# Windowed cross-attention block with residual, row normalisation and 4-bit quantised feed-forward

A Trainium2 kernel in raw Bass, and a series of changes to it. Each change is traced through the code, then its result is given.

The kernel handles 32 batches in 8 steps of 4, and `run_steps` gives PE, ACT, DVE and Pool the same software pipeline of 8 slots per step, with the steps in the middle placed in a `Fori` loop. Within a step PE computes window scores into three PSUM banks, ACT exponentiates, Pool sums and normalises, DVE takes maxima and inverts, ACT and DVE split the probabilities into fp16 parts, and PE multiplies by the values. The output projection, residual, second normalisation and feed-forward of a step run in slots 5 to 7 of the next step, while the query, key and value projections for the step ahead run in slots 0 to 6. SP loads the inputs and stores `x1`. Order between engines, and between dependent instructions on one engine, comes from counting semaphores; after the setup, most thresholds are computed from the step number by `Step.after` and `Step.before`.

## The inputs

The reference program's inputs, by name, type and shape:

~~~text
x: float32 [32, 64, 512]
ctx_4096: float32 [32, 64, 512]
L0_xattn_Wq: float32 [64, 64]
L0_xattn_bq: float32 [64]
L0_xattn_Wk: float32 [64, 64]
L0_xattn_bk: float32 [64]
L0_xattn_Wv: float32 [64, 64]
L0_xattn_bv: float32 [64]
L0_xattn_Wo: float32 [64, 64]
L0_xattn_bo: float32 [64]
L0_ffn_qweight: int32 [64, 512]
L0_ffn_qzeros: int32 [4, 64]
L0_ffn_scales: float16 [4, 512]
L0_ffn_g_idx: int32 [512]
L0_ffn_bias: float16 [512]
~~~

## The kernel

This version passes the check below.

~~~python
from contextlib import ExitStack
import concourse.bass as bass
from concourse import mybir
F32 = mybir.dt.float32
BF16 = mybir.dt.bfloat16
F16 = mybir.dt.float16
I32 = mybir.dt.int32
ALU = mybir.AluOpType
ACT = mybir.ActivationFunctionType
AX = mybir.AxisListType
P = 128
B, C, T = 32, 64, 512
H, WIN = 8, 16
HD = C // H
PAIRS = 2
NB = 2 * PAIRS
STEPS = B // NB
QB = 16
KB = 32
NU = T // QB
LEFT = WIN // 2
TP = (NU - 1) * QB + KB
OCT = 8
NQ = NU // 4
SLOTS = 8
GROUPS, IN_F, OUT_F = 4, 512, 512
NIB = 8
KC = IN_F // P
EPS = 1e-5
MASKED = -1e30
T_LAG, AV_LAG = 4, 5
S_BANKS = 3
LEVELS = 5
LAST_ON_BANK = {0: 6, 1: 7, 2: 5}
class Step:
    def __init__(self, i, k):
        self.i, self.k = i, k
        self.par = k % 2
    def after(self, per, event=0):
        return self.i * (2 * per) + (self.k * per + event + 1)
    def before(self, per):
        return self.i * (2 * per) + self.k * per
    def shift(self, d):
        return Step(self.i, self.k + d)
def run_steps(eng, step):
    step(Step(0, 0), False, True, True)
    with eng.Fori(0, (STEPS - 2) // 2) as i:
        step(Step(i, 1), True, True, True)
        step(Step(i, 2), True, True, True)
    step(Step(0, STEPS - 1), True, True, False)
    step(Step(0, STEPS), True, False, False)
def build(nc, x, ctx_in, wq, bq, wk, bk, wv, bv, wo, bo, qweight, qzeros, scales, g_idx, bias, out):
    x_v = x.rearrange("(n q b) c t -> n (b c) q t", q=PAIRS, b=2)
    ctx_v = ctx_in.rearrange("(n q b) c t -> n (b c) q t", q=PAIRS, b=2)
    out_v = out.rearrange("(n q b) c t -> n (b c) q t", q=PAIRS, b=2)
    with ExitStack() as es:
        def sb(name, shape, dt=F32):
            return es.enter_context(nc.sbuf_tensor(name, shape, dt))
        def ps(name):
            return es.enter_context(nc.psum_tensor(name, [P, 512], F32))
        def sem(name):
            return es.enter_context(nc.semaphore(name))
        x_sb = sb("x_sb", [P, PAIRS, T])
        c_sb = sb("c_sb", [P, PAIRS, T])
        stats = sb("stats", [P, PAIRS, 6])
        mean_var = sb("mean_var", [P, PAIRS, 2])
        rstd = sb("rstd", [P, PAIRS])
        xn = sb("xn", [P, PAIRS, T])
        q32 = sb("q32", [P, T])
        k32 = sb("k32", [P, T])
        q_parts = sb("q_parts", [P, 2, PAIRS, T], F16)
        k_parts = [sb(f"k_parts{i}", [P, 2, PAIRS, TP], F16) for i in range(2)]
        q_diag = [sb(f"q_diag{i}", [P, 2 * PAIRS * NU, H, QB], F16) for i in range(2)]
        v32 = sb("v32", [P, 2, TP])
        vt32 = sb("vt32", [P, 2 * NU * KB])
        v_parts = sb("v_parts", [P, 2, 2 * NU * KB], F16)
        v_diag = sb("v_diag", [P, 2 * 2, NU, NB, KB], F16)
        row_max = sb("row_max", [P, S_BANKS, 16], BF16)
        probs = sb("probs", [P, NU // OCT, OCT, NB, KB])
        tree = sb("tree", [P, 16, 30])
        row_sum = sb("row_sum", [P, 2, 16])
        inv_sum = sb("inv_sum", [P, 2, 16])
        pt = sb("pt", [P, 2, 2, 4, P], F16)
        own = sb("own", [P, 512])
        att = sb("att", [P, NQ, 2, 64])
        xr_sb = sb("xr_sb", [P, PAIRS, T])
        x1 = sb("x1", [P, PAIRS, T])
        stats2 = sb("stats2", [P, PAIRS, 6])
        mean_var2 = sb("mean_var2", [P, PAIRS, 2])
        rstd2 = sb("rstd2", [P, PAIRS])
        minus_half = sb("minus_half", [P, PAIRS])
        eps = sb("eps", [P, PAIRS])
        gate = sb("gate", [P, 1])
        x2 = sb("x2", [P, PAIRS, T])
        x2_parts = sb("x2_parts", [P, PAIRS, 2, T], F16)
        x2t = sb("x2t", [P, PAIRS, 2 * KC * P], F16)
        ff16 = sb("ff16", [P, T], F16)
        ffb = sb("ffb", [P, T], F16)
        wq_t = sb("wq_t", [P, P])
        wk_t = sb("wk_t", [P, P])
        wv_t = sb("wv_t", [P, P])
        wo_t = sb("wo_t", [P, 4, P])
        bq_sb = sb("bq_sb", [P, 1])
        bk_sb = sb("bk_sb", [P, 1])
        bv_sb = sb("bv_sb", [P, 2])
        bo_sb = sb("bo_sb", [P, 1])
        bias_sb = sb("bias_sb", [P, OUT_F], F16)
        ident = sb("ident", [P, P])
        ident16 = sb("ident16", [P, P], F16)
        minus_ident = sb("minus_ident", [P, P], BF16)
        row_pick = sb("row_pick", [P, P], BF16)
        window = sb("window", [P, 16, KB], BF16)
        head_of_row = sb("head_of_row", [P, H])
        head_of_col = sb("head_of_col", [P, 4])
        batch_of_row = sb("batch_of_row", [P, NB])
        w_ffn = sb("w_ffn", [P, KC, OUT_F], F16)
        scratch = v_diag[:, :, :, :, :].rearrange("p a u b c -> p (a u b c)")
        early = probs[:, :, :, :, :].rearrange("p o u b w -> p (o u b w)")
        wq_in, wk_in, wv_in = (early[:, n * P:(n + 1) * P] for n in range(3))
        wo_in = early[:, 4 * P:8 * P].rearrange("p (n c) -> p n c", c=P)
        def carve(at, n, dt):
            size = {I32: 2, F32: 2, F16: 1}[dt]
            return scratch[:, at:at + n * size].bitcast(dt)
        part_i = carve(0, 4, I32)
        part_f = carve(8, 4, F32)
        col_i = carve(16, P, I32)
        col_f = carve(16 + 256, P, F32)
        t_i = carve(16 + 512, P, I32)
        t_f = carve(16 + 768, P, F32)
        lo_f = carve(16 + 1024, KB, F32)
        hi_f = carve(16 + 1088, KB, F32)
        shift_i = carve(16 + 1152, 2, I32)
        word_i = carve(2048, KC * OUT_F, I32)
        nib_i = carve(2048 + 4096, KC * OUT_F, I32)
        z_in = carve(2048 + 8192, OUT_F // NIB, I32)
        z_i = carve(2048 + 8192 + 128, OUT_F, I32)
        g_i = carve(2048 + 9216 + 256, IN_F, I32)
        g_f = carve(2048 + 10240 + 256, IN_F, F32)
        gneg_f = carve(2048 + 11264 + 256, IN_F, F32)
        q4_in = q_diag[1][:, :, :, :].rearrange("p a b c -> p (a b c)")
        nib_f = q4_in[:, 0:2 * KC * OUT_F].bitcast(F32)
        lev_h = q4_in[:, 4096:4096 + KC * OUT_F]
        z_h = q4_in[:, 8192:8192 + OUT_F]
        s_h = q4_in[:, 8704:8704 + OUT_F]
        hot_h = q4_in[:, 9216:9216 + IN_F]
        ps_s = [ps(f"ps_s{i}") for i in range(S_BANKS)]
        ps_t = [ps(f"ps_t{i}") for i in range(2)]
        ps_o = ps("ps_o")
        ps_m = [ps(f"ps_m{i}") for i in range(2)]
        setup_loaded = sem("setup_loaded")
        setup_zeroed = sem("setup_zeroed")
        iotas = sem("iotas")
        consts = sem("consts")
        setup_pe = sem("setup_pe")
        wt_copied = sem("wt_copied")
        x_in = sem("x_in")
        c_in = sem("c_in")
        xr_in = sem("xr_in")
        stored = [sem(f"stored{i}") for i in range(PAIRS)]
        half_ready = sem("half_ready")
        x_stats = sem("x_stats")
        x_var = sem("x_var")
        x_rstd = sem("x_rstd")
        x1_stats = sem("x1_stats")
        x1_var = sem("x1_var")
        x1_rstd = sem("x1_rstd")
        xn_ready = sem("xn_ready")
        q_done = sem("q_done")
        k_done = sem("k_done")
        v_done = sem("v_done")
        q_out = sem("q_out")
        k_out = sem("k_out")
        v_out = sem("v_out")
        q_rest = sem("q_rest")
        k_rest = sem("k_rest")
        q_diag_ready = sem("q_diag_ready")
        vt_ready = sem("vt_ready")
        v_main = sem("v_main")
        v_rest = sem("v_rest")
        v_diag_ready = sem("v_diag_ready")
        scored = sem("scored")
        maxed = sem("maxed")
        shifted = sem("shifted")
        exped = sem("exped")
        summing = sem("summing")
        inverted = sem("inverted")
        normed = sem("normed")
        turned = sem("turned")
        p_main = sem("p_main")
        p_rest = sem("p_rest")
        valued = sem("valued")
        owned = sem("owned")
        att_ready = sem("att_ready")
        wo_done = sem("wo_done")
        x1_ready = sem("x1_ready")
        x2_ready = sem("x2_ready")
        x2_main = sem("x2_main")
        x2_rest = sem("x2_rest")
        ft_done = sem("ft_done")
        ft_out = sem("ft_out")
        ff_done = sem("ff_done")
        ff_out = sem("ff_out")
        ffb_ready = sem("ffb_ready")
        out_ready = sem("out_ready")
        N_LOADS = 2 * (2 + 2 + 4) + 6 + 2 * NB + 1 + KC + 3
        def x_row(at, view):
            if isinstance(at.i, int):
                return view[2 * at.i + at.k]
            return view[bass.ds(at.i * 2 + at.k, 1), :, :, :].rearrange("n p q t -> (n p) q t")
        def bank_of_probs(k):
            return probs[:, k // 2, :, k % 2:NB:2, :]
        block = es.enter_context(nc.Block())
        @block.sync
        def _(sp):
            def load(at):
                if at.k > 0:
                    sp.wait_ge(xn_ready, at.before(2))
                sp.dma_start(x_sb[:, :, :], x_row(at, x_v)).then_inc(x_in, 16)
                if at.k > 0:
                    sp.wait_ge(k_done, at.before(2))
                    sp.wait_ge(v_done, at.before(2))
                sp.dma_start(c_sb[:, :, :], x_row(at, ctx_v)).then_inc(c_in, 16)
            def load_residual(at):
                sp.wait_ge(x1_ready, at.before(2))
                sp.dma_start(xr_sb[:, :, :], x_row(at, x_v)).then_inc(xr_in, 16)
            def store(at):
                for pr in range(PAIRS):
                    sp.wait_ge(out_ready, at.after(2, pr))
                    sp.dma_start(x_row(at, out_v)[:, pr, :], x1[:, pr, :]).then_inc(stored[pr], 16)
            load(Step(0, 0))
            sp.wait_ge(setup_zeroed, 4)
            for b in range(2):
                r = slice(b * C, (b + 1) * C)
                sp.dma_start(wq_in[r, r], wq).then_inc(setup_loaded, 16)
                sp.dma_start(wk_in[r, r], wk).then_inc(setup_loaded, 16)
                for half in range(2):
                    rows = slice(half * 64 + b * 32, half * 64 + b * 32 + 32)
                    sp.dma_start(wv_in[rows, r], wv[half * 32:half * 32 + 32, :]).then_inc(setup_loaded, 16)
                    for pr in range(PAIRS):
                        cols = slice((2 * pr + b) * 32, (2 * pr + b) * 32 + 32)
                        sp.dma_start(wo_in[r, 2 * pr + half, cols],
                                     wo[:, half * 32:half * 32 + 32]).then_inc(setup_loaded, 16)
            for b in range(2):
                r = slice(b * C, (b + 1) * C)
                sp.dma_start(bq_sb[r, :], bq.unsqueeze(1)).then_inc(setup_loaded, 16)
                sp.dma_start(bk_sb[r, :], bk.unsqueeze(1)).then_inc(setup_loaded, 16)
                sp.dma_start(bo_sb[r, :], bo.unsqueeze(1)).then_inc(setup_loaded, 16)
            for b in range(NB):
                for half in range(2):
                    sp.dma_start(bv_sb[b * 32:b * 32 + 32, half:half + 1],
                                 bv[half * 32:half * 32 + 32].unsqueeze(1)).then_inc(setup_loaded, 16)
            sp.dma_start(bias_sb[:, :], bias.unsqueeze(0).broadcast_to([P, OUT_F])).then_inc(setup_loaded, 16)
            for c in range(KC):
                words = qweight[c * 16:(c + 1) * 16, :].unsqueeze(1).broadcast_to([16, NIB, OUT_F])
                sp.dma_start(word_i[:, c * OUT_F:(c + 1) * OUT_F], words).then_inc(setup_loaded, 16)
            sp.dma_start(z_in[0:GROUPS, :], qzeros).then_inc(setup_loaded, 16)
            sp.dma_start(s_h[0:GROUPS, :], scales).then_inc(setup_loaded, 16)
            sp.dma_start(g_i[0:GROUPS, :], g_idx.unsqueeze(0).broadcast_to([GROUPS, IN_F])).then_inc(setup_loaded, 16)
            load(Step(0, 1))
            load(Step(0, 2))
            load_residual(Step(0, 0))
            with sp.Fori(0, (STEPS - 4) // 2) as i:
                for k in (3, 4):
                    load(Step(i, k))
                    load_residual(Step(i, k - 2))
                    store(Step(i, k - 3))
            load(Step(0, STEPS - 1))
            load_residual(Step(0, STEPS - 3))
            store(Step(0, STEPS - 4))
            load_residual(Step(0, STEPS - 2))
            store(Step(0, STEPS - 3))
            load_residual(Step(0, STEPS - 1))
            store(Step(0, STEPS - 2))
            store(Step(0, STEPS - 1))
            for pr in range(PAIRS):
                sp.wait_ge(stored[pr], 16 * STEPS)
        @block.gpsimd
        def _(pool):
            for tile in (wq_in, wk_in, wv_in):
                pool.memset(tile[:, :], 0.0).then_inc(setup_zeroed, 1)
            pool.memset(wo_in[:, :, :], 0.0).then_inc(setup_zeroed, 1)
            pool.iota(part_i[:, 0:1], pattern=[[0, 1]], base=0, channel_multiplier=1).then_inc(iotas, 1)
            pool.iota(col_i[:, :], pattern=[[1, P]], base=0, channel_multiplier=0).then_inc(iotas, 1)
            pool.iota(t_i[:, :], pattern=[[0, H], [1, QB]], base=0, channel_multiplier=0).then_inc(iotas, 1)
            pool.memset(minus_half[:, :], -0.5).then_inc(half_ready, 1)
            pool.memset(eps[:, :], EPS).then_inc(half_ready, 1)
            pool.wait_ge(half_ready, 2)
            def root(at, mv, var_done, rs, rs_done):
                pool.wait_ge(var_done, at.after(2, 1))
                pool.tensor_tensor(rs[:, :], mv[:, :, 1], eps[:, :], ALU.add).then_inc(rs_done, 1)
                pool.wait_ge(rs_done, at.after(2, 0))
                pool.tensor_tensor(rs[:, :], rs[:, :], minus_half[:, :], ALU.pow).then_inc(rs_done, 1)
            def rest_of_pair(at, pr):
                pool.wait_ge(q_out, at.after(2, pr))
                if pr == 0:
                    pool.wait_ge(q_diag_ready, at.before(1))
                pool.tensor_tensor(q_parts[:, 1, pr, :], q32[:, :], q_parts[:, 0, pr, :],
                                   ALU.subtract).then_inc(q_rest, 1)
                pool.wait_ge(k_out, at.after(2, pr))
                real = slice(LEFT, LEFT + T)
                pool.tensor_tensor(k_parts[at.par][:, 1, pr, real], k32[:, :],
                                   k_parts[at.par][:, 0, pr, real], ALU.subtract).then_inc(k_rest, 1)
            def rest_of_v(at):
                pool.wait_ge(v_main, at.after(1))
                pool.tensor_tensor(v_parts[:, 1, :], vt32[:, :], v_parts[:, 0, :],
                                   ALU.subtract).then_inc(v_rest, 1)
            def sum_rows(at, k):
                pool.wait_ge(exped, at.after(8, k))
                src, width, lo = bank_of_probs(k), KB // 2, 0
                for level in range(LEVELS):
                    a, b = src[..., 0:width], src[..., width:2 * width]
                    if level:
                        pool.wait_ge(summing, at.after(8 * LEVELS, LEVELS * k + level - 1))
                    if level == LEVELS - 1:
                        if at.k > 0 or k >= 2:
                            pool.wait_ge(inverted, at.before(8) + k - 1)
                        dst = row_sum[:, k % 2, :].unsqueeze(2)
                    else:
                        dst = tree[:, :, lo:lo + width]
                        src = dst
                    if level == 0:
                        dst = dst.rearrange("p (u q) w -> p u q w", q=PAIRS)
                    pool.tensor_tensor(dst, a, b, ALU.add).then_inc(summing, 1)
                    lo += width
                    width //= 2
            def normalise(at, k):
                pool.wait_ge(inverted, at.after(8, k))
                src = bank_of_probs(k)
                inv = inv_sum[:, k % 2, :].rearrange("p (u q) -> p u q", q=PAIRS)
                pool.tensor_tensor(src, src, inv.unsqueeze(3).broadcast_to([P, OCT, PAIRS, KB]),
                                   ALU.mult).then_inc(normed, 1)
            def step(at, prev, cur, nxt):
                for s in range(SLOTS):
                    if s >= 1 and cur:
                        sum_rows(at, s - 1)
                    if s == 0 and prev:
                        sum_rows(at.shift(-1), 7)
                    if s >= 2 and cur:
                        normalise(at, s - 2)
                    if s < 2 and prev:
                        normalise(at.shift(-1), s + 6)
                    if nxt and s == 0:
                        root(at.shift(1), mean_var, x_var, rstd, x_rstd)
                    if prev and s == 5:
                        root(at.shift(-1), mean_var2, x1_var, rstd2, x1_rstd)
                    if nxt and s == 3:
                        rest_of_pair(at.shift(1), 0)
                    if nxt and s == 4:
                        rest_of_pair(at.shift(1), 1)
                    if nxt and s == 6:
                        rest_of_v(at.shift(1))
            root(Step(0, 0), mean_var, x_var, rstd, x_rstd)
            rest_of_pair(Step(0, 0), 0)
            rest_of_pair(Step(0, 0), 1)
            rest_of_v(Step(0, 0))
            run_steps(pool, step)
        @block.scalar
        def _(act):
            act.wait_ge(setup_loaded, 16 * N_LOADS)
            def q_and_k_out(at, pr):
                act.wait_ge(q_done, at.after(2, pr))
                if not (at.k == 0 and pr == 0):
                    act.wait_ge(q_rest, at.before(2) + pr)
                if not at.k == 0 and pr == 0:
                    act.wait_ge(q_diag_ready, at.before(1))
                act.activation(q32[:, :], ps_m[0][:, :], ACT.Identity, bias=bq_sb[:, 0:1])
                act.activation(q_parts[:, 0, pr, :], ps_m[0][:, :], ACT.Identity,
                               bias=bq_sb[:, 0:1]).then_inc(q_out, 1)
                act.wait_ge(k_done, at.after(2, pr))
                if not (at.k == 0 and pr == 0):
                    act.wait_ge(k_rest, at.before(2) + pr)
                act.activation(k32[:, :], ps_m[1][:, :], ACT.Identity, bias=bk_sb[:, 0:1])
                act.activation(k_parts[at.par][:, 0, pr, LEFT:LEFT + T], ps_m[1][:, :], ACT.Identity,
                               bias=bk_sb[:, 0:1]).then_inc(k_out, 1)
            def v_half_out(at, half):
                act.wait_ge(v_done, at.after(2, half))
                act.wait_ge(vt_ready, at.before(2))
                act.activation(v32[:, half, LEFT:LEFT + T], ps_m[half][:, :], ACT.Identity,
                               bias=bv_sb[:, half:half + 1]).then_inc(v_out, 1)
            def main_of_v(at):
                act.wait_ge(vt_ready, at.after(2, 1))
                act.wait_ge(v_diag_ready, at.before(2))
                act.activation(v_parts[:, 0, :], vt32[:, :], ACT.Copy).then_inc(v_main, 1)
            def exp_bank(at, k):
                act.wait_ge(shifted, at.after(8, k))
                if at.k > 0:
                    act.wait_ge(turned, at.shift(-1).after(8, 2 * (k // 2) + 1))
                act.activation(bank_of_probs(k),
                               ps_s[k % S_BANKS][:, :].rearrange("p (u q w) -> p u q w", q=PAIRS, w=KB),
                               ACT.Exp, scale=float(HD) ** -0.5).then_inc(exped, 1)
            def main_of_probs(at, q):
                act.wait_ge(turned, at.after(8, q))
                if at.k > 0 or q >= 2:
                    act.wait_ge(valued, at.before(8) + q - 1)
                act.activation(pt[:, q % 2, 0, :, :],
                               ps_t[q % 2][:, :].rearrange("p (u c) -> p u c", c=P), ACT.Copy).then_inc(p_main, 1)
            def main_of_x2(at, pr):
                act.wait_ge(x2_ready, at.after(2, pr))
                act.wait_ge(ft_done, at.before(2) + pr)
                act.activation(x2_parts[:, pr, 0, :], x2[:, pr, :], ACT.Copy).then_inc(x2_main, 1)
            def x2_turned_out(at, pr):
                act.wait_ge(ft_done, at.after(2, pr))
                act.wait_ge(ff_done, at.before(2) + pr)
                act.activation(x2t[:, pr, :], ps_m[pr][:, :].bitcast(F16), ACT.Copy).then_inc(ft_out, 1)
            def ffn_out(at, pr):
                act.wait_ge(ff_done, at.after(2, pr))
                act.wait_ge(ffb_ready, at.before(2) + pr)
                act.activation(ff16[:, :], ps_m[pr][:, :], ACT.Copy).then_inc(ff_out, 1)
            def step(at, prev, cur, nxt):
                for s in range(SLOTS):
                    if s >= 1 and cur:
                        exp_bank(at, s - 1)
                    if s == 0 and prev:
                        exp_bank(at.shift(-1), 7)
                    if nxt and s in (2, 3):
                        q_and_k_out(at.shift(1), s - 2)
                    if s >= T_LAG and cur:
                        main_of_probs(at, s - T_LAG)
                    if s < T_LAG and prev:
                        main_of_probs(at.shift(-1), s + SLOTS - T_LAG)
                    if nxt and s == 4:
                        v_half_out(at.shift(1), 0)
                        v_half_out(at.shift(1), 1)
                    if nxt and s == 6:
                        main_of_v(at.shift(1))
                    if prev and s == 6:
                        main_of_x2(at.shift(-1), 0)
                        main_of_x2(at.shift(-1), 1)
                    if prev and s == 7:
                        for pr in range(PAIRS):
                            x2_turned_out(at.shift(-1), pr)
                        for pr in range(PAIRS):
                            ffn_out(at.shift(-1), pr)
            q_and_k_out(Step(0, 0), 0)
            q_and_k_out(Step(0, 0), 1)
            v_half_out(Step(0, 0), 0)
            v_half_out(Step(0, 0), 1)
            main_of_v(Step(0, 0))
            run_steps(act, step)
        @block.vector
        def _(dve):
            done = [0]
            def in_order(instruction):
                done[0] += 1
                instruction.then_inc(consts, 1)
                dve.wait_ge(consts, done[0])
            for par in range(2):
                in_order(dve.memset(k_parts[par][:, :, :, :], 0.0))
            in_order(dve.memset(v32[:, :, :], 0.0))
            dve.wait_ge(iotas, 3)
            in_order(dve.tensor_scalar(part_i[:, 1:2], part_i[:, 0:1], 63, None, ALU.bitwise_and))
            in_order(dve.tensor_scalar(part_i[:, 2:3], part_i[:, 1:2], 3, None, ALU.logical_shift_right))
            in_order(dve.tensor_scalar(part_i[:, 3:4], part_i[:, 0:1], 5, None, ALU.logical_shift_right))
            in_order(dve.tensor_scalar(shift_i[:, 0:1], part_i[:, 0:1], 7, 2, ALU.bitwise_and,
                                       ALU.logical_shift_left))
            in_order(dve.tensor_scalar(shift_i[:, 1:2], part_i[:, 0:1], 31, 3, ALU.bitwise_and,
                                       ALU.logical_shift_right))
            in_order(dve.tensor_copy(part_f[:, :], part_i[:, :]))
            in_order(dve.tensor_copy(col_f[:, :], col_i[:, :]))
            in_order(dve.tensor_copy(t_f[:, :], t_i[:, :]))
            in_order(dve.tensor_scalar(ident[:, :], col_f[:, :], part_f[:, 0:1], None, ALU.is_equal))
            in_order(dve.tensor_scalar(minus_ident[:, :], ident[:, :], -1.0, None, ALU.mult))
            in_order(dve.tensor_copy(ident16[:, :], ident[:, :]))
            in_order(dve.tensor_scalar(row_pick[:, :], t_f[:, :], part_f[:, 1:2], None, ALU.is_equal))
            in_order(dve.tensor_scalar(head_of_row[:, :], col_f[:, 0:H], part_f[:, 2:3], None, ALU.is_equal))
            in_order(dve.tensor_scalar(batch_of_row[:, :], col_f[:, 0:NB], part_f[:, 3:4], None, ALU.is_equal))
            in_order(dve.tensor_scalar(t_f[:, 0:KB], col_f[:, 0:KB], part_f[:, 1:2], None, ALU.subtract))
            in_order(dve.tensor_scalar(lo_f[:, :], t_f[:, 0:KB], 0.0, MASKED, ALU.is_lt, ALU.mult))
            in_order(dve.tensor_scalar(hi_f[:, :], t_f[:, 0:KB], float(WIN - 1), MASKED, ALU.is_gt, ALU.mult))
            in_order(dve.tensor_tensor(lo_f[:, :], lo_f[:, :], hi_f[:, :], ALU.add))
            in_order(dve.tensor_copy(window[:, :, :], lo_f[:, :].unsqueeze(1).broadcast_to([P, 16, KB])))
            in_order(dve.tensor_copy(part_f[:, 0:1], shift_i[:, 1:2]))
            in_order(dve.tensor_scalar(head_of_col[:, :], col_f[:, 0:4], part_f[:, 0:1], None, ALU.is_equal))
            dve.wait_ge(setup_loaded, 16 * N_LOADS)
            in_order(dve.tensor_copy(part_f[:, 0:1], part_i[:, 0:1]))
            zi = z_i[0:GROUPS, :].rearrange("g (w j) -> g w j", j=NIB)
            for j in range(NIB):
                in_order(dve.tensor_scalar(zi[:, :, j], z_in[0:GROUPS, :], 4 * j, 15,
                                           ALU.logical_shift_right, ALU.bitwise_and))
            in_order(dve.tensor_copy(z_h[0:GROUPS, :], z_i[0:GROUPS, :]))
            g, neg = g_f[0:GROUPS, :], gneg_f[0:GROUPS, :]
            in_order(dve.tensor_copy(g, g_i[0:GROUPS, :]))
            in_order(dve.tensor_scalar(neg, g, 0.0, float(GROUPS), ALU.is_lt, ALU.mult))
            in_order(dve.tensor_tensor(g, g, neg, ALU.add))
            in_order(dve.tensor_scalar(g, g, 0.0, float(GROUPS - 1), ALU.max, ALU.min))
            in_order(dve.tensor_scalar(hot_h[0:GROUPS, :], g, part_f[0:GROUPS, 0:1], None, ALU.is_equal))
            hot_at = done[0]
            in_order(dve.tensor_tensor(nib_i[:, :], word_i[:, :],
                                       shift_i[:, 0:1].broadcast_to([P, KC * OUT_F]),
                                       ALU.logical_shift_right))
            in_order(dve.tensor_scalar(nib_i[:, :], nib_i[:, :], 15, None, ALU.bitwise_and))
            in_order(dve.tensor_copy(nib_f[:, :], nib_i[:, :]))
            for c in range(KC):
                cols = slice(c * OUT_F, (c + 1) * OUT_F)
                dve.wait_ge(setup_pe, 2 * c + 1)
                in_order(dve.tensor_tensor(lev_h[:, cols], nib_f[:, cols], ps_t[0][:, :], ALU.subtract))
                dve.wait_ge(setup_pe, 2 * c + 2)
                in_order(dve.tensor_tensor(w_ffn[:, c, :], lev_h[:, cols], ps_t[1][:, :], ALU.mult))
            dve.wait_ge(setup_pe, 2 * KC + 1)
            for n, tile in enumerate((wq_t, wk_t, wv_t)):
                dve.tensor_copy(tile[:, :], ps_m[0][:, n * P:(n + 1) * P]).then_inc(wt_copied, 1)
            dve.wait_ge(setup_pe, 2 * KC + 2)
            dve.tensor_copy(wo_t[:, :, :], ps_m[1][:, :].rearrange("p (n c) -> p n c", c=P)).then_inc(wt_copied, 1)
            assert hot_at == HOT_AT, hot_at
            def moments(at, src, st, stats_done, mv, var_done):
                for pr in range(PAIRS):
                    dve.bn_stats(st[:, pr, :], src[:, pr, :]).then_inc(stats_done, 1)
                dve.wait_ge(stats_done, at.after(2, 1))
                dve.memset(gate[:, :], 0.0)
                for pr in range(PAIRS):
                    dve.bn_aggr(mv[:, pr, :], st[:, pr, :]).then_inc(var_done, 1)
            def normed_rows(at, src, dst, mv, rs, ready):
                for pr in range(PAIRS):
                    dve.tensor_scalar(dst[:, pr, :], src[:, pr, :], mv[:, pr, 0:1], rs[:, pr:pr + 1],
                                      ALU.subtract, ALU.mult).then_inc(ready, 1)
            def moments_x(at):
                dve.wait_ge(x_in, at.before(16) + 16)
                moments(at, x_sb, stats, x_stats, mean_var, x_var)
            def norm_x(at):
                dve.wait_ge(x_rstd, at.after(2, 1))
                dve.wait_ge(q_done, at.before(2))
                normed_rows(at, x_sb, xn, mean_var, rstd, xn_ready)
            def q_diagonals(at, heads):
                if heads[0] == 0:
                    dve.wait_ge(q_rest, at.after(2, 1))
                    if at.k >= 2 or not isinstance(at.i, int):
                        dve.wait_ge(scored, at.shift(-1).before(8))
                src = q_parts[:, :, :, :].rearrange("p a q t -> p (a q t)").rearrange("p (u t) -> p u t", t=QB)
                for h in heads:
                    op = dve.tensor_scalar(q_diag[at.par][:, :, h, :], src, head_of_row[:, h:h + 1], None, ALU.mult)
                if heads[-1] == H - 1:
                    op.then_inc(q_diag_ready, 1)
            def turn_v(at, half):
                dve.wait_ge(v_out, at.after(2, half))
                if half == 0:
                    dve.wait_ge(v_rest, at.before(1))
                keys = v32[:, half, :]
                src = bass.AP(keys.tensor, keys.offset, [keys.ap[0], [QB, NU], [1, KB]])
                dst = vt32[:, half * NU * KB:(half + 1) * NU * KB].rearrange("p (u c) -> p u c", c=KB)
                dve.transpose(dst, src).then_inc(vt_ready, 1)
            def v_diagonals(at, part):
                dve.wait_ge(v_rest, at.after(1))
                dve.wait_ge(valued, at.before(8) - (4 if part == 0 and at.k else 0))
                blocks = slice(part * NU // 2, (part + 1) * NU // 2)
                src = v_parts[:, :, :].rearrange("p a (f u c) -> p (a f) u c", f=2, c=KB)[:, :, blocks, :]
                for b in range(NB):
                    op = dve.tensor_scalar(v_diag[:, :, blocks, b, :], src, batch_of_row[:, b:b + 1], None, ALU.mult)
                op.then_inc(v_diag_ready, 1)
            def maxima(at, k):
                dve.wait_ge(scored, at.after(8, k))
                dve.tensor_reduce(row_max[:, k % S_BANKS, :],
                                  ps_s[k % S_BANKS][:, :].rearrange("p (c w) -> p c w", w=KB),
                                  AX.X, ALU.max).then_inc(maxed, 1)
            def invert(at, k):
                dve.wait_ge(summing, at.after(8 * LEVELS, LEVELS * k + LEVELS - 1))
                if at.k > 0 or k >= 2:
                    dve.wait_ge(normed, at.before(8) + k - 1)
                dve.reciprocal(inv_sum[:, k % 2, :], row_sum[:, k % 2, :]).then_inc(inverted, 1)
            def rest_of_probs(at, q):
                dve.wait_ge(p_main, at.after(8, q))
                dve.tensor_tensor(pt[:, q % 2, 1, :, :], ps_t[q % 2][:, :].rearrange("p (u c) -> p u c", c=P),
                                  pt[:, q % 2, 0, :, :], ALU.subtract).then_inc(p_rest, 1)
            def own_heads(at, q):
                dve.wait_ge(valued, at.after(8, q))
                if at.k > 0 or q > 0:
                    dve.wait_ge(att_ready, at.before(8) + q)
                mask = head_of_col[:, :].unsqueeze(1).unsqueeze(3).broadcast_to([P, 8, 4, QB])
                dve.tensor_tensor(own[:, :].rearrange("p (a h t) -> p a h t", h=4, t=QB),
                                  ps_o[:, :].rearrange("p (a h t) -> p a h t", h=4, t=QB),
                                  mask, ALU.mult).then_inc(owned, 1)
                dve.wait_ge(owned, at.after(8, q))
                if q == 0:
                    dve.wait_ge(wo_done, at.before(2))
                dve.tensor_reduce(att[:, q, :, :].rearrange("p f (u t) -> p (f u) t", t=QB),
                                  own[:, :].rearrange("p (a h t) -> p a t h", h=4, t=QB),
                                  AX.X, ALU.add).then_inc(att_ready, 1)
            def residual(at):
                dve.wait_ge(xr_in, at.before(16) + 16)
                for pr in range(PAIRS):
                    dve.wait_ge(wo_done, at.after(2, pr))
                    dve.wait_ge(stored[pr], at.before(16))
                    dve.scalar_tensor_tensor(x1[:, pr, :], ps_m[pr][:, :], bo_sb[:, 0:1], xr_sb[:, pr, :],
                                             ALU.add, ALU.add).then_inc(x1_ready, 1)
            def moments_x1(at):
                dve.wait_ge(x1_ready, at.after(2, 1))
                moments(at, x1, stats2, x1_stats, mean_var2, x1_var)
            def norm_x1(at):
                dve.wait_ge(x1_rstd, at.after(2, 1))
                normed_rows(at, x1, x2, mean_var2, rstd2, x2_ready)
            def rest_of_x2(at, pr):
                dve.wait_ge(x2_main, at.after(2, pr))
                dve.wait_ge(x2_ready, at.after(2, pr))
                dve.tensor_tensor(x2_parts[:, pr, 1, :], x2[:, pr, :], x2_parts[:, pr, 0, :],
                                  ALU.subtract).then_inc(x2_rest, 1)
            def outputs(at, pr):
                dve.wait_ge(ff_out, at.after(2, pr))
                dve.wait_ge(out_ready, at.before(2) + pr)
                dve.tensor_tensor(ffb[:, :], ff16[:, :], bias_sb[:, :], ALU.add).then_inc(ffb_ready, 1)
                dve.wait_ge(ffb_ready, at.after(2, pr))
                dve.tensor_tensor(x1[:, pr, :], x1[:, pr, :], ffb[:, :], ALU.add).then_inc(out_ready, 1)
            def step(at, prev, cur, nxt):
                for s in range(SLOTS):
                    if cur:
                        maxima(at, s)
                    if s >= 2 and cur:
                        invert(at, s - 2)
                    if s < 2 and prev:
                        invert(at.shift(-1), s + 6)
                    if nxt and s == 0:
                        moments_x(at.shift(1))
                    if s >= T_LAG and cur:
                        rest_of_probs(at, s - T_LAG)
                    if s < T_LAG and prev:
                        rest_of_probs(at.shift(-1), s + SLOTS - T_LAG)
                    if s >= AV_LAG and cur:
                        own_heads(at, s - AV_LAG)
                    if s < AV_LAG and prev:
                        own_heads(at.shift(-1), s + SLOTS - AV_LAG)
                    if nxt and s == 0:
                        norm_x(at.shift(1))
                    if nxt and s == 4:
                        q_diagonals(at.shift(1), range(0, 3))
                    if nxt and s == 5:
                        turn_v(at.shift(1), 0)
                        turn_v(at.shift(1), 1)
                        q_diagonals(at.shift(1), range(3, 6))
                    if nxt and s == 6:
                        q_diagonals(at.shift(1), range(6, H))
                    if cur and s in (2, 5):
                        v_diagonals(at, s // 4)
                    if prev and s == 5:
                        residual(at.shift(-1))
                        moments_x1(at.shift(-1))
                    if prev and s == 6:
                        norm_x1(at.shift(-1))
                        rest_of_x2(at.shift(-1), 0)
                        rest_of_x2(at.shift(-1), 1)
                    if prev and s == 7:
                        outputs(at.shift(-1), 0)
                        outputs(at.shift(-1), 1)
            first = Step(0, 0)
            moments_x(first)
            norm_x(first)
            turn_v(first, 0)
            turn_v(first, 1)
            q_diagonals(first, range(H))
            run_steps(dve, step)
        @block.tensor
        def _(pe):
            pe.wait_ge(consts, HOT_AT)
            for c in range(KC):
                hot = hot_h[0:GROUPS, c * P:(c + 1) * P]
                if c:
                    pe.wait_ge(consts, HOT_AT + 3 + 2 * (c - 1) + 1)
                pe.matmul(ps_t[0][:, :], hot, z_h[0:GROUPS, :], start=True, stop=True).then_inc(setup_pe, 1)
                if c:
                    pe.wait_ge(consts, HOT_AT + 3 + 2 * (c - 1) + 2)
                pe.matmul(ps_t[1][:, :], hot, s_h[0:GROUPS, :], start=True, stop=True).then_inc(setup_pe, 1)
            pe.wait_ge(setup_loaded, 16 * N_LOADS)
            for n, tile in enumerate((wq_in, wk_in, wv_in)):
                last = pe.transpose(ps_m[0][:, n * P:(n + 1) * P], tile[:, :], ident[:, :])
            last.then_inc(setup_pe, 1)
            for n in range(4):
                last = pe.transpose(ps_m[1][:, n * P:(n + 1) * P], wo_in[:, n, :], ident[:, :])
            last.then_inc(setup_pe, 1)
            pe.wait_ge(wt_copied, 4)
            def project_q_k(at, pr):
                pe.wait_ge(xn_ready, at.after(2, pr))
                if pr == 0 and at.k > 0:
                    pe.wait_ge(v_out, at.before(2))
                    pe.wait_ge(ff_out, at.shift(-1).before(2) - 2 if at.k > 1 or not isinstance(at.i, int) else 0)
                if pr == 1:
                    pe.wait_ge(q_out, at.after(2, 0))
                pe.matmul(ps_m[0][:, :], wq_t[:, :], xn[:, pr, :], start=True, stop=True).then_inc(q_done, 1)
                if pr == 0:
                    pe.wait_ge(c_in, at.before(16) + 16)
                if pr == 1:
                    pe.wait_ge(k_out, at.after(2, 0))
                pe.matmul(ps_m[1][:, :], wk_t[:, :], c_sb[:, pr, :],
                          start=True, stop=True).then_inc(k_done, 1)
            def project_v(at, half):
                pe.wait_ge(k_out if half else q_out, at.after(2, 1))
                for pr in range(PAIRS):
                    last = pe.matmul(ps_m[half][pr * 64:pr * 64 + 64, :], wv_t[:, half * 64:half * 64 + 64],
                                     c_sb[:, pr, :], start=True, stop=True)
                last.then_inc(v_done, 1)
            def scores(at, k):
                octet, side = k // 2, k % 2
                bank = ps_s[k % S_BANKS]
                if k == 0:
                    pe.wait_ge(q_diag_ready, at.after(1))
                    pe.wait_ge(k_rest, at.after(2, 1))
                if k >= S_BANKS:
                    pe.wait_ge(exped, at.after(8, k - S_BANKS))
                elif at.k > 0:
                    pe.wait_ge(exped, at.shift(-1).after(8, LAST_ON_BANK[k]))
                rows = slice(side * 64, side * 64 + 64)
                pe.matmul(bank[:, :], row_pick[rows, :],
                          window[rows, :, :].rearrange("p c w -> p (c w)"),
                          start=True, stop=False, skip_group_check=True)
                for u in range(OCT):
                    for pr in range(PAIRS):
                        blk = octet * OCT + u
                        cell = (u * PAIRS + pr) * KB
                        for qp, kp in ((0, 0), (0, 1), (1, 0)):
                            last = pe.matmul(bank[:, cell:cell + KB],
                                             q_diag[at.par][rows, (qp * PAIRS + pr) * NU + blk, :, :]
                                             .rearrange("p h t -> p (h t)"),
                                             k_parts[at.par][rows, kp, pr, blk * QB:blk * QB + KB],
                                             start=False, stop=False, skip_group_check=True)
                last.then_inc(scored, 1)
            def shift_scores(at, k):
                pe.wait_ge(maxed, at.after(8, k))
                pe.matmul(ps_s[k % S_BANKS][:, :].rearrange("p (c w) -> p c w", w=KB), minus_ident[:, :],
                          row_max[:, k % S_BANKS, :].unsqueeze(2).broadcast_to([P, 16, KB]),
                          start=False, stop=True, skip_group_check=True).then_inc(shifted, 1)
            def turn_probs(at, q):
                pe.wait_ge(normed, at.after(8, 2 * (q // 2) + 1))
                if at.k > 0 or q >= 2:
                    pe.wait_ge(p_rest, at.before(8) + q - 1)
                for j in range(4):
                    last = pe.transpose(ps_t[q % 2][:, j * P:(j + 1) * P],
                                        probs[:, q // 2, 4 * (q % 2) + j, :, :].rearrange("p b w -> p (b w)"),
                                        ident[:, :])
                last.then_inc(turned, 1)
            def values(at, q):
                if q in (0, NQ // 2):
                    pe.wait_ge(v_diag_ready, at.after(2, q // (NQ // 2)))
                pe.wait_ge(p_rest, at.after(8, q))
                if at.k > 0 or q > 0:
                    pe.wait_ge(owned, at.before(8) + q)
                for half in range(2):
                    for j in range(4):
                        cell = (half * 4 + j) * 64
                        terms = ((0, 0), (0, 1), (1, 0))
                        for n, (vp, pp) in enumerate(terms):
                            last = pe.matmul(ps_o[:, cell:cell + 64],
                                             v_diag[:, vp * 2 + half, 4 * q + j, :, :]
                                             .rearrange("p b c -> p (b c)"),
                                             pt[:, q % 2, pp, j, half * 64:half * 64 + 64],
                                             start=n == 0, stop=n == len(terms) - 1)
                last.then_inc(valued, 1)
            def project_out(at, nxt):
                pe.wait_ge(att_ready, at.after(8, NQ - 1))
                if nxt:
                    pe.wait_ge(v_out, at.shift(2).after(2, 1))
                else:
                    pe.wait_ge(ff_out, at.before(2))
                for pr in range(PAIRS):
                    for half in range(2):
                        last = pe.matmul(ps_m[pr][:, :], wo_t[:, 2 * pr + half, :],
                                         att[:, :, half, :], start=half == 0, stop=half == 1)
                    last.then_inc(wo_done, 1)
            def turn_x2(at, pr):
                pe.wait_ge(x2_rest, at.after(2, pr))
                for part in range(2):
                    for c in range(KC):
                        n = part * KC + c
                        last = pe.transpose(ps_m[pr][:, :].bitcast(F16)[:, n * P:(n + 1) * P],
                                            x2_parts[:, pr, part, c * P:(c + 1) * P], ident16[:, :])
                last.then_inc(ft_done, 1)
            def feed_forward(at, pr):
                pe.wait_ge(ft_out, at.after(2, pr))
                for n in range(2 * KC):
                    last = pe.matmul(ps_m[pr][:, :], x2t[:, pr, n * P:(n + 1) * P], w_ffn[:, n % KC, :],
                                     start=n == 0, stop=n == 2 * KC - 1)
                last.then_inc(ff_done, 1)
            def step(at, prev, cur, nxt):
                for s in range(SLOTS):
                    if cur:
                        scores(at, s)
                    if s >= 1 and cur:
                        shift_scores(at, s - 1)
                    if s == 0 and prev:
                        shift_scores(at.shift(-1), 7)
                    if s >= T_LAG and cur:
                        turn_probs(at, s - T_LAG)
                    if s < T_LAG and prev:
                        turn_probs(at.shift(-1), s + SLOTS - T_LAG)
                    if prev and s == 5:
                        project_out(at.shift(-1), nxt)
                    if s >= AV_LAG and cur:
                        values(at, s - AV_LAG)
                    if s < AV_LAG and prev:
                        values(at.shift(-1), s + SLOTS - AV_LAG)
                    if nxt and s in (1, 2):
                        project_q_k(at.shift(1), s - 1)
                    if nxt and s == 3:
                        project_v(at.shift(1), 0)
                        project_v(at.shift(1), 1)
                    if prev and s == 7:
                        turn_x2(at.shift(-1), 0)
                        turn_x2(at.shift(-1), 1)
                        feed_forward(at.shift(-1), 0)
                        feed_forward(at.shift(-1), 1)
            first = Step(0, 0)
            project_q_k(first, 0)
            project_q_k(first, 1)
            project_v(first, 0)
            project_v(first, 1)
            run_steps(pe, step)
HOT_AT = 3 + 21 + 1 + NIB + 1 + 5
_INS = ['x', 'ctx_4096', 'L0_xattn_Wq', 'L0_xattn_bq', 'L0_xattn_Wk', 'L0_xattn_bk', 'L0_xattn_Wv', 'L0_xattn_bv',
        'L0_xattn_Wo', 'L0_xattn_bo', 'L0_ffn_qweight', 'L0_ffn_qzeros', 'L0_ffn_scales', 'L0_ffn_g_idx',
        'L0_ffn_bias']
def kernel(**inputs):
    import numpy as _np
    import concourse.bacc as _bacc
    from concourse import mybir as _mybir
    from concourse.bass_utils import run_bass_kernel_spmd as _run
    nc = _bacc.Bacc("TRN2", target_bir_lowering=False, num_devices=1)
    arrays, args = {}, []
    for name in _INS:
        a = _np.ascontiguousarray(inputs[name])
        arrays[f"in_{name}"] = a
        args.append(nc.dram_tensor(f"in_{name}", a.shape, _mybir.dt.from_np(a.dtype), kind="ExternalInput").ap())
    result = nc.dram_tensor("result", (B, C, T), F32, kind="ExternalOutput").ap()
    build(nc, *args, result)
    r = _run(nc, [arrays], core_ids=[0])
    return r.results[0]["result"]
~~~

## The check

Each version is built for the chip and then run in the instruction-level simulator with its race detector on. The run must end, and the outputs must be finite and agree with the reference within bounds. A version can fail by a data race (a PSUM bank conflict among them), a semaphore race, a deadlock, NaN or inf, wrong values, a read of memory that it has not written, or a refusal by the build. The simulator fills memory that was never written with NaN and refuses most reads of bytes that still belong to an earlier tile.

## Change 1, to the kernel above

~~~diff
--- before.py
+++ after.py
@@ -44,9 +44,11 @@
         return Step(self.i, self.k + d)
 def run_steps(eng, step):
     step(Step(0, 0), False, True, True)
-    with eng.Fori(0, (STEPS - 2) // 2) as i:
-        step(Step(i, 1), True, True, True)
+    step(Step(0, 1), True, True, True)
+    with eng.Fori(0, (STEPS - 4) // 2) as i:
         step(Step(i, 2), True, True, True)
+        step(Step(i, 3), True, True, True)
+    step(Step(0, STEPS - 2), True, True, True)
     step(Step(0, STEPS - 1), True, True, False)
     step(Step(0, STEPS), True, False, False)
 def build(nc, x, ctx_in, wq, bq, wk, bk, wv, bv, wo, bo, qweight, qzeros, scales, g_idx, bias, out):
@@ -400,7 +402,8 @@
                 act.activation(x2_parts[:, pr, 0, :], x2[:, pr, :], ACT.Copy).then_inc(x2_main, 1)
             def x2_turned_out(at, pr):
                 act.wait_ge(ft_done, at.after(2, pr))
-                act.wait_ge(ff_done, at.before(2) + pr)
+                if at.k > 0:
+                    act.wait_ge(ff_done, at.shift(-1).after(2, pr))
                 act.activation(x2t[:, pr, :], ps_m[pr][:, :].bitcast(F16), ACT.Copy).then_inc(ft_out, 1)
             def ffn_out(at, pr):
                 act.wait_ge(ff_done, at.after(2, pr))
@@ -523,7 +526,7 @@
             def q_diagonals(at, heads):
                 if heads[0] == 0:
                     dve.wait_ge(q_rest, at.after(2, 1))
-                    if at.k >= 2 or not isinstance(at.i, int):
+                    if at.k >= 2:
                         dve.wait_ge(scored, at.shift(-1).before(8))
                 src = q_parts[:, :, :, :].rearrange("p a q t -> p (a q t)").rearrange("p (u t) -> p u t", t=QB)
                 for h in heads:
@@ -668,7 +671,8 @@
                 pe.wait_ge(xn_ready, at.after(2, pr))
                 if pr == 0 and at.k > 0:
                     pe.wait_ge(v_out, at.before(2))
-                    pe.wait_ge(ff_out, at.shift(-1).before(2) - 2 if at.k > 1 or not isinstance(at.i, int) else 0)
+                    if at.k > 2:
+                        pe.wait_ge(ff_out, at.shift(-2).before(2))
                 if pr == 1:
                     pe.wait_ge(q_out, at.after(2, 0))
                 pe.matmul(ps_m[0][:, :], wq_t[:, :], xn[:, pr, :], start=True, stop=True).then_inc(q_done, 1)
~~~

One more step is unrolled on each side of the Fori loop in run_steps, and the waits in x2_turned_out, q_diagonals and project_q_k are rewritten around at.k. Two things are to be checked: whether project_q_k's ff_out wait covers the last ffn_out read of ps_m at every step, and whether the new ff_done count in x2_turned_out covers feed_forward's last read of x2t[:, pr, :].

`project_q_k` for step m runs in PE slots 1 and 2 of step m - 1. `ffn_out` for step j runs in slot 7 of step j + 1. The last one ahead of `project_q_k` is therefore step m - 3's, which brings `ff_out` to 2(m - 3) + 2 = 2(m - 2). `at.shift(-2).before(2)` is the same number: 2, 4, 6, 8, 10 for m = 3 to 7. The loop passes `at.k` 3 and 4, so the wait is always issued there. For m = 0, 1, 2 that step m - 3 does not exist, and the skipped wait protects nothing.

`x2t[:, pr, :]` has its own half per pair. `feed_forward` of step n - 1, pair `pr`, gives increment 2(n - 1) + pr + 1, and `at.shift(-1).after(2, pr)` equals it. The increment sits on the last of eight matmuls, which complete in program order according to the Trainium skill's page "TensorE: Matmul & The Clock Gate". The loop passes k = 1 and 2 here; k = 0 is step 0 alone, the first write. `q_diagonals` still waits from step 2 on, since the loop passes 3 and 4.

Verdict: it passes the check.

Result: the version passed the check.

## Change 2, on top of change 1

~~~diff
--- before.py
+++ after.py
@@ -402,8 +402,7 @@
                 act.activation(x2_parts[:, pr, 0, :], x2[:, pr, :], ACT.Copy).then_inc(x2_main, 1)
             def x2_turned_out(at, pr):
                 act.wait_ge(ft_done, at.after(2, pr))
-                if at.k > 0:
-                    act.wait_ge(ff_done, at.shift(-1).after(2, pr))
+                act.wait_ge(ff_done, at.before(2) + pr)
                 act.activation(x2t[:, pr, :], ps_m[pr][:, :].bitcast(F16), ACT.Copy).then_inc(ft_out, 1)
             def ffn_out(at, pr):
                 act.wait_ge(ff_done, at.after(2, pr))
~~~

The ff_done wait in x2_turned_out becomes unconditional again, with the count at.before(2) + pr in place of at.shift(-1).after(2, pr). Two things are to be checked: whether PE can raise ff_done to the pr == 1 count without the ft_out that x2_turned_out has yet to give, and whether each count covers the previous step's feed_forward reads of x2t[:, pr, :].

For step n the new counts are 2n for pair 0 and 2n + 1 for pair 1. ACT issues pair 0 first. PE issues `turn_x2` for both pairs, then `feed_forward` for pair 0, then for pair 1. `feed_forward` of pair 0 waits for `ft_out` 2n + 1, which ACT's pair 0 call gives after `ft_done` 2n + 1 and `ff_done` 2n, the total that steps 0 to n - 1 leave. Its last matmul raises `ff_done` to 2n + 1, the count that ACT's pair 1 call awaits. The `ft_out` 2n + 2 from that call is needed by `feed_forward` of pair 1, which PE issues later. No circle forms.

`x2t[:, pr, :]` is separate for each pair. In step n - 1, pair 0's reads end with increment 2n - 1 and pair 1's with 2n, each on the last of eight matmuls, and PE completes matmuls in program order. Pair 0's wait for 2n covers both, and pair 1's wait for 2n + 1 covers 2n. In step 0 the counts are 0 and 1, and the 1 comes from pair 0 of that same step.

Verdict: it passes the check.

Result: the version passed the check.

## Change 3, on top of change 2

~~~diff
--- before.py
+++ after.py
@@ -28,7 +28,7 @@
 KC = IN_F // P
 EPS = 1e-5
 MASKED = -1e30
-T_LAG, AV_LAG = 4, 5
+T_LAG, AV_LAG, OWN_LAG = 3, 4, 5
 S_BANKS = 3
 LEVELS = 5
 LAST_ON_BANK = {0: 6, 1: 7, 2: 5}
~~~

The lags T_LAG and AV_LAG become 3 and 4, which moves the transposes, splits, value products and head sums one slot earlier, and an unread OWN_LAG is added. Two things are to be checked: whether v_diagonals' valued and v_diag_ready ordering with values holds at the new lag, and whether the wo_done count own_heads awaits at q == 0 is raised without work DVE issues after that wait.

`v_diagonals` writes blocks 0 to 15 in slot 2 and 16 to 31 in slot 5. With `AV_LAG` 4, `values` q = 0 to 3 run in slots 4 to 7 and q = 4 to 7 in slots 0 to 3 of the next step. After step 0, the slot 2 write in step n awaits `valued` 8n - 4, given in slot 7 of step n - 1; the slot 5 write awaits 8n, given in slot 3. The readers await `v_diag_ready` 2n + 1 in slot 4 and 2n + 2 in slot 0 of step n + 1. This ordering holds.

`own_heads` with q = 0 now falls in DVE slot 4. In step 1 it awaits `wo_done` 2, with 0 given. PE's `project_out` of step 0 is in slot 5, behind `turn_probs` of q = 2, which awaits `normed` 8 + 3 + 1 = 12 and sees 11. The twelfth is Pool's `normalise` of bank 3, which awaits `inverted` 12. That is DVE's `invert(at, s - 2)` in slot 5, behind the wait in slot 4. DVE, PE and Pool hold one another, and the kernel deadlocks.

Verdict: it deadlocks.

Result: the version deadlocked.

~~~text
DeadlockException: Deadlock detected!
simulate(): machine quiescent with 13 timeline(s) still parked — deadlock:
  Core 0: DVE waits for PE, PE waits for PL, PL waits for DVE.
  The program has branches, so an instruction said to be still to come may never run.
  Core 0: DVE is stuck at I-2104 (TensorReduce, kernel.py:576): wo_done (Sem145) is 0 and must be >= 2. PE I-4132 (Matmult, kernel.py:754) would add 1, but comes 7 instructions after I-4124, where PE is stuck; 11 more instructions would add to it.
  Core 0: PE is stuck at I-4124 (EventSemaphore, just before kernel.py:725): normed (Sem138) is 11 and must be >= 12. PL I-434 (TensorTensor, kernel.py:332) would add 1, but PL is stuck at it; 36 more instructions would add 
~~~

## Change 4, to the kernel above

~~~diff
--- before.py
+++ after.py
@@ -506,7 +506,7 @@
                 for pr in range(PAIRS):
                     dve.bn_stats(st[:, pr, :], src[:, pr, :]).then_inc(stats_done, 1)
                 dve.wait_ge(stats_done, at.after(2, 1))
-                dve.memset(gate[:, :], 0.0)
+                dve.wait_ge(half_ready, 2)
                 for pr in range(PAIRS):
                     dve.bn_aggr(mv[:, pr, :], st[:, pr, :]).then_inc(var_done, 1)
             def normed_rows(at, src, dst, mv, rs, ready):
~~~

In moments, the DVE memset of gate between the stats_done wait and the bn_aggr calls is replaced by a wait for half_ready to reach 2. Two things are to be checked: whether the stats_done wait alone makes both bn_stats results visible to bn_aggr, and whether Pool brings half_ready to 2 without depending on anything DVE does after this wait.

Each `bn_stats` carries `.then_inc(stats_done, 1)`, two per step, so after step n's pair the count is 2n + 2. `dve.wait_ge(stats_done, at.after(2, 1))` asks for exactly 2n + 2 and stands before both `bn_aggr` calls. The Trainium skill's page "VectorE: DVE Perf Modes" names a semaphore as sufficient for a read after a write on this engine, so the results are visible without an instruction in between. In the other direction, `norm_x` waits for `x_rstd` 2n + 2, which Pool's `root` gives after `x_var` 2n + 2, so the next step's `bn_stats` follows these `bn_aggr` reads; `norm_x1` waits for `x1_rstd` in the same way.

On Pool the queue opens with four memsets, three iotas and then the memsets of `minus_half` and `eps`, each adding 1 to `half_ready`. Pool's first wait, `pool.wait_ge(half_ready, 2)`, comes after them. The count therefore reaches 2 from Pool's own work, with DVE in no part of it. The threshold is the constant 2 in all sixteen calls of `moments`, eight for `x_sb` and eight for `x1`, and a count that has reached 2 satisfies every one.

Verdict: it passes the check.

Result: the version passed the check.

## Change 5, on top of change 2

~~~diff
--- before.py
+++ after.py
@@ -637,9 +637,8 @@
                         norm_x1(at.shift(-1))
                         rest_of_x2(at.shift(-1), 0)
                         rest_of_x2(at.shift(-1), 1)
-                    if prev and s == 7:
-                        outputs(at.shift(-1), 0)
-                        outputs(at.shift(-1), 1)
+                    if nxt and s >= 5:
+                        q_diagonals(at.shift(1), {5: range(0, 2), 6: range(2, 5), 7: range(5, H)}[s])
             first = Step(0, 0)
             moments_x(first)
             norm_x(first)
~~~

In DVE's step, the two outputs calls at slot 7 give way to q_diagonals calls at slots 5 to 7, while the q_diagonals calls at slots 4 to 6 stay. Two things are to be checked: whether q_diag_ready rises once per step, after the last write of q_diag, and whether out_ready and ffb_ready reach the counts that store and ffn_out await.

`q_diagonals` signals `q_diag_ready` when `heads[-1] == H - 1`. In step 0 the kept call with `range(6, H)` in slot 6 ends on head 7, and so does the added `range(5, H)` in slot 7. The call for `first` gave 1, so the count is 2 after the kept call and 3 after slot 7.

`scores` of step 1 waits for `pe.wait_ge(q_diag_ready, at.after(1))`, which is 2. The added `range(2, 5)` follows the second signal in slot 6 and rewrites heads 2 to 4 of `q_diag[1]`, head 2 first. Each score matmul reads `q_diag[at.par][rows, (qp * PAIRS + pr) * NU + blk, :, :]` across all eight heads, so PE reads bytes whose last write is not ordered before the read.

With `outputs` gone, `out_ready` and `ffb_ready` stay at 0. `store` of step 0 awaits `out_ready` 1, and ACT's `ffn_out` for pair 1 of step 0 awaits `ffb_ready` 1 in slot 7 of step 1, which would block for ever. The scores of step 1 begin in slot 0, so the data race is met first.

Verdict: it fails with a data race.

Result: the version failed with a data race.

~~~text
RaceCondition: Single-core race (core 0)
READ(q_diag1) without proper synchronization with prior op WRITE(q_diag1) which is DVE instruction #118, but this READ is only synchronized with DVE instructions through #117.
Prior Instruction I-2013 : DVE TensorScalarPtr out=[dt.float16@q_diag1_set+32:[[16384, 128], [128, 128], [1, 16]]] in=[dt.float16@q_parts_set:[[2048, 128], [1, 2048]], dt.float32@head_of_row_set+2:[[8, 128], [1, 1]]] op0=AluOpType.mult reverse0=False op1=AluOpType.bypass reverse1=False apply_transpose=False is_tensor_scalar_addr=False is_scalar_tensor_tensor=False is_tensor_tensor_scan=False negate_second_output=False 
[cut]
~~~

## Change 6, to the kernel above

~~~diff
--- before.py
+++ after.py
@@ -396,11 +396,13 @@
                                ps_t[q % 2][:, :].rearrange("p (u c) -> p u c", c=P), ACT.Copy).then_inc(p_main, 1)
             def main_of_x2(at, pr):
                 act.wait_ge(x2_ready, at.after(2, pr))
-                act.wait_ge(ft_done, at.before(2) + pr)
+                if at.k > 0:
+                    act.wait_ge(ft_done, at.shift(-1).after(2, pr))
                 act.activation(x2_parts[:, pr, 0, :], x2[:, pr, :], ACT.Copy).then_inc(x2_main, 1)
             def x2_turned_out(at, pr):
                 act.wait_ge(ft_done, at.after(2, pr))
-                act.wait_ge(ff_done, at.before(2) + pr)
+                if at.k > 0:
+                    act.wait_ge(ff_done, at.shift(-1).after(2, pr))
                 act.activation(x2t[:, pr, :], ps_m[pr][:, :].bitcast(F16), ACT.Copy).then_inc(ft_out, 1)
             def ffn_out(at, pr):
                 act.wait_ge(ff_done, at.after(2, pr))
~~~

In main_of_x2 and x2_turned_out, the ft_done and ff_done waits now name the same pair of the previous step and are issued only when at.k > 0. Two things are to be checked: whether turn_x2 has finished reading x2_parts before main_of_x2 rewrites it in loop steps with at.k equal to 0, and whether feed_forward's reads of x2t likewise precede x2_turned_out there.

In the loop, `Step(i, 1)` shifted by -1 has `at.k` 0 and is step 2i: 0, 2 and 4. Step 0 is the first write of `x2_parts`. For 2 and 4 the earlier reads by PE are `turn_x2` of step 2i - 1, which bring `ft_done` to 4i. In slot 7 of the preceding step ACT itself ran `x2_turned_out` for pair 1, whose kept `act.wait_ge(ft_done, at.after(2, pr))` asks for 2(2i - 1) + 2 = 4i. `main_of_x2` stands behind that wait in ACT's stream. The increment is on the last of eight transposes, and PE completes matmuls in program order, so the reads are over.

`feed_forward` of step 2i - 1 brings `ff_done` to 4i. In that same slot 7, `ffn_out` for pair 1 issued `act.wait_ge(ff_done, at.after(2, pr))` with 4i, ahead of step 2i's `x2_turned_out`, so `x2t` is free too.

For steps 1, 3, 5, 6 and 7 `at.k` is above 0, and both waits ask for 2(n - 1) + pr + 1, the increment that the same pair gave in the previous step.

Verdict: it passes the check.

Result: the version passed the check.
